# A change to a kernel

A Trainium2 kernel in raw Bass. Each change is traced through the code before it is run; then its result is given, and at the end why.

## The inputs

From the reference program:

~~~python
kernel_name = 'mk_dlrm_tower_d1_rec_r8_5e5980'
~~~

The reference program's inputs, by name, type and shape:

~~~text
r_dense_features: float32 [2048, 128]
ids: int32 [2048, 26]
tbl_0: float32 [1000, 128]
tbl_1: float32 [1250, 128]
tbl_2: float32 [12500, 128]
tbl_3: float32 [125000, 128]
tbl_4: float32 [1000, 128]
tbl_5: float32 [1000, 128]
tbl_6: float32 [12500, 128]
tbl_7: float32 [1250, 128]
tbl_8: float32 [1000, 128]
tbl_9: float32 [12500, 128]
tbl_10: float32 [12500, 128]
tbl_11: float32 [12500, 128]
tbl_12: float32 [1250, 128]
tbl_13: float32 [1000, 128]
tbl_14: float32 [12500, 128]
tbl_15: float32 [1250, 128]
tbl_16: float32 [12500, 128]
tbl_17: float32 [1000, 128]
tbl_18: float32 [12500, 128]
tbl_19: float32 [1250, 128]
tbl_20: float32 [1250, 128]
tbl_21: float32 [1250, 128]
tbl_22: float32 [1250, 128]
tbl_23: float32 [1000, 128]
tbl_24: float32 [1250, 128]
tbl_25: float32 [1000, 128]
W_top1: float32 [607, 512]
b_top1: float32 [512]
W_top2: float32 [512, 256]
b_top2: float32 [256]
W_top3: float32 [256, 1]
~~~

## The kernel

This version passes the check below.

~~~python
from contextlib import ExitStack
import concourse.bass as bass
from concourse import mybir
P = 128
ALU = mybir.AluOpType
ACT = mybir.ActivationFunctionType
F32 = mybir.dt.float32
I32 = mybir.dt.int32
U32 = mybir.dt.uint32
F32R = mybir.dt.float32r
VECTORS = 27
SPREAD = (1, 5, 6, 9, 14, 18, 24, 26, 2)
ORDER = [f for f in range(VECTORS) if f not in SPREAD] + list(SPREAD)
def dlrm_tower(nc, dense, ids, ids_by_round, tables, w1, w1_laid, w2, small_laid, out):
    B, D = dense.shape
    F = len(tables)
    N = F + 1
    H1, H2 = w1.shape[1], w2.shape[1]
    M1, M2 = H1 // P, H2 // P
    PAIRS = N * (N - 1) // 2
    R = 2 * P
    ROUNDS = B // R
    assert D == P and B % (2 * R) == 0 and w1.shape[0] == 2 * D + PAIRS and N == VECTORS
    PASSES = ROUNDS // 2
    Q = 4
    UNITS = 2
    QS = P // (UNITS * Q)
    COLS = 15
    JG = -(-COLS // Q)
    count = [min(JG, COLS - g * JG) for g in range(Q)]
    SECOND = 14
    merged = [(max(1, g * JG), min(12, g * JG + JG - 1) - max(1, g * JG) + 1) for g in range(Q)]
    PER_UNIT = Q * Q
    NA = ND = UNITS * PER_UNIT
    U = UNITS * 2
    NP = 32
    PAIR = 2 * N
    SLOT = 64
    assert QS * SLOT == 2 * 512 and PAIR <= SLOT
    NR = N - len(SPREAD)
    groups = [list(range(a, min(a + 4, NR))) for a in range(0, NR, 4)]
    NG = len(groups)
    X = len(SPREAD)
    V = tables[SPREAD[0] - 1].shape[0]
    KP = 125
    KH = 4
    KT = [tables[f - 1].shape[0] // KP for f in SPREAD]
    T0 = [sum(KT[:n]) for n in range(X + 1)]
    LONG, SHORT = max(KT), min(KT)
    assert all(tables[f - 1].shape[0] == KP * KT[n] for n, f in enumerate(SPREAD))
    PARTS = [{8: ((0, 4), (4, 4)), 10: ((0, 3), (3, 3), (6, 2), (8, 2))}[kt] for kt in KT]
    H0 = [sum(len(p) for p in PARTS[:n]) for n in range(X + 1)]
    H = H0[X]
    RING = 4
    NB = 3
    assert X == 9 and NG == 5 and H % RING == 0 and X % NB == 0
    with ExitStack() as ctx:
        def sb(name, shape, dt=F32):
            return ctx.enter_context(nc.sbuf_tensor(name, shape, dt))
        def ps(name, shape):
            return ctx.enter_context(nc.psum_tensor(name, shape, F32))
        def sem(name):
            return ctx.enter_context(nc.semaphore(name))
        ident = sb("ident", [P, P])
        idx_sb = sb("idx_sb", [P, 4, NR - 1], I32)
        idx = [idx_sb[:, v] for v in range(4)]
        rows = [sb(f"rows{u}", [P, NR, D]) for u in range(2)]
        vecs = [sb(f"vecs{s}", [P, 2, P, NP]) for s in range(2)]
        inter = sb("inter", [P, JG, P])
        x_hi = sb("x_hi", [P, JG + 1, R], F32R)
        x_lo = sb("x_lo", [P, JG + 1, R], F32R)
        w_hi = sb("w_hi", [P, JG + 1, H1], F32R)
        w_lo = sb("w_lo", [P, JG + 1, H1], F32R)
        w2_sb = sb("w2_sb", [P, M1, H2])
        small = sb("small", [P, M1 + 2 * M2])
        b1_sb, b2_sb, w3_sb = small[:, 0:M1], small[:, M1:M1 + M2], small[:, M1 + M2:]
        h1_sb = sb("h1_sb", [P, M1, R])
        h2_sb = h1_sb[:, 0:M2, :]
        w_dense1, w_dense2 = [w2_sb[:, m * (M1 // 2):(m + 1) * (M1 // 2), :].rearrange("p m n -> p (m n)") for m in range(2)]
        assert (M1 // 2) * H2 == H1
        ids_sb = sb("ids_sb", [P, NB, R], I32)
        ids_first = w2_sb[:].bitcast(I32)
        assert H2 == R
        y_wide = sb("y_wide", [P, 2 * R])
        y_sb = y_wide[0:1].rearrange("p (r n) -> p r n", r=2)
        unread = y_wide[64:P, 0:448]
        row_of_i = [inter[:, n, 0:kt].bitcast(I32) for n, kt in enumerate((LONG, SHORT))]
        mask_i = inter[:, 2, 0:JG].bitcast(I32)
        mask_f = inter[:, 3, 0:JG]
        t_hi = sb("t_hi", [P, T0[X], D], F32R)
        t_lo = sb("t_lo", [P, T0[X], D], F32R)
        mask = sb("mask", [P, JG], I32)
        onehot = [sb(f"onehot{n}", [P, KH, R], F32R) for n in range(RING)]
        W_PIECES = ((0, 2), (4, 5), (2, 4))
        FIRST_W, DENSE_W, LAST_W = range(X, X + 3)
        PIECES = [*range(X), FIRST_W, DENSE_W, LAST_W]
        N_PIECES = X + len(W_PIECES)
        SIZE = SHORT * D
        assert 8 * SIZE <= 2 * P * NP and SIZE == 2 * H1 == M1 * R and sorted(PIECES) == list(range(N_PIECES))
        def split_count(n):
            return PIECES.index(n) + 1
        def piece(n, hi):
            if n < X:
                return (t_hi if hi else t_lo)[0:KP, T0[n]:T0[n + 1]].rearrange("p t d -> p (t d)")
            a, b = W_PIECES[n - X]
            return (w_hi if hi else w_lo)[:, a:b, :].rearrange("p j n -> p (j n)")
        def staged_piece(n):
            if n < X:
                at = (n if n < 8 else (n - 8) * 2) * SIZE
                return vecs[1][:].rearrange("p t b n -> p (t b n)")[0:KP, at:at + KT[n] * D]
            if n == DENSE_W:
                return w_dense1
            return h1_sb[:].rearrange("p m r -> p (m r)")
        vec_ps = [ps(f"vec_ps{k}", [P, 512]) for k in range(2)]
        dots_ps = ps("dots_ps", [P, QS, SLOT])
        late_ps = ps("late_ps", [P, 2, 512])
        row_ps = late_ps[:, 0]
        row_of = {LONG: row_ps[:, 0:LONG], SHORT: row_ps[:, LONG:LONG + SHORT]}
        fetch_ps = late_ps[:, 1, 0:R]
        last_dots_ps = late_ps[:].rearrange("p k (s c) -> p (k s) c", c=SLOT)
        mlp_ps = [ps(f"mlp_ps{m}", [P, 512])[:, 0:R] for m in range(2)]
        ident_set = sem("ident_set")
        ident_made = sem("ident_made")
        rows_counted = sem("rows_counted")
        rows_cast = sem("rows_cast")
        ids_in = [sem(f"ids_in{n}") for n in range(NB)]
        ids_first_in = [sem(f"ids_first_in{n}") for n in range(2)]
        mask_begun = sem("mask_begun")
        mask_steps = sem("mask_steps")
        staged = [sem(f"staged{n}") for n in range(N_PIECES)]
        hi_made = sem("hi_made")
        lo_made = sem("lo_made")
        pads_zero = sem("pads_zero")
        dense_w_in = sem("dense_w_in")
        mlp_w_in = sem("mlp_w_in")
        dense_w_sum = sem("dense_w_sum")
        x_hi_made = sem("x_hi_made")
        x_lo_made = sem("x_lo_made")
        idx_in = [sem(f"idx_in{v}") for v in range(4)]
        dense_in = [sem(f"dense_in{u}") for u in range(2)]
        gathered = [[sem(f"gathered{u}_{k}") for k in range(NG)] for u in range(2)]
        tiles_begun = sem("tiles_begun")
        pauses_begun = sem("pauses_begun")
        pauses_made = sem("pauses_made")
        transposed = sem("transposed")
        vecs_by_act = sem("vecs_by_act")
        vecs_by_dve = sem("vecs_by_dve")
        compared = sem("compared")
        onehot_used = sem("onehot_used")
        fetched = sem("fetched")
        dots_done = sem("dots_done")
        inter_by_act = sem("inter_by_act")
        inter_by_dve = sem("inter_by_dve")
        quadrants_begun = sem("quadrants_begun")
        h1_done = sem("h1_done")
        relu1_done = sem("relu1_done")
        h2_done = sem("h2_done")
        relu2_done = sem("relu2_done")
        y_done = sem("y_done")
        y_kept = sem("y_kept")
        y_free = sem("y_free")
        out_written = [sem(f"out_written{r}") for r in range(2)]
        FIRST_TURNS = (1, 3, 4, 6, 7)
        def groups_of(tiles):
            return (tiles + 2) * NG
        def static(i):
            return isinstance(i, int)
        def items_made(i, r, k=0):
            return i * (2 * X) + (r + 1) * X + k
        def halves_made(i, r, k=0):
            return i * (2 * H) + (r + 1) * H + H0[k]
        def part_buffer(k, h):
            return onehot[(H0[k] + h) % RING]
        def first_loads(place, end=X):
            return len([k for k in range(NB + M1, end) if k % NB == place])
        def ids_count(i, r, k):
            if r < 0:
                return first_loads(k % NB, k + 1) * 16
            return i * (2 * (X // NB) * 16) + (first_loads(k % NB) + r * (X // NB) + k // NB + 1) * 16
        def passes(eng, step, last_step):
            step((0, 0), None)
            with eng.Fori(0, PASSES - 1) as i:
                step((i, 1), (i, 0))
                step((i + 1, 0), (i, 1))
            last_step(PASSES - 1)
        block = ctx.enter_context(nc.Block())
        @block.sync
        def _(sp):
            def load_idx(i, v):
                sp.dma_start(idx[v][:], ids[bass.ds(i * (4 * P) + v * P, P), :]).then_inc(idx_in[v], 16)
            def load_dense(i, v):
                u = v % 2
                sp.dma_start(rows[u][:, 0, :], dense[bass.ds(i * (4 * P) + v * P, P), :]).then_inc(dense_in[u], 16)
            def load_table(n):
                src = tables[SPREAD[n] - 1].rearrange("(p t) d -> p (t d)", t=KT[n])
                for a, b in ((0, 112), (112, KP)):
                    sp.dma_start(staged_piece(n)[a:b], src[a:b]).then_inc(staged[n], 16)
            def load_ids(i, r, k):
                r, k = r + k // X, k % X
                if r < 0:
                    sp.wait_ge(compared, H0[(k - NB if k - NB >= NB + M1 else k % NB) + 1])
                else:
                    done = halves_made(i, r) + H0[k - NB + 1] if k >= NB else halves_made(i, r) - H + H0[X + k - NB + 1]
                    sp.wait_ge(compared, done)
                sp.dma_start(ids_sb[0:KP, k % NB, :],
                             ids_by_round[bass.ds(i * 2 + r + 1, 1), k * R:(k + 1) * R].to_broadcast([KP, R])).then_inc(
                    ids_in[k % NB], 16)
            def load_first_ids(n, place, first, items):
                src = ids_by_round[0:1, first * R:(first + items) * R]
                sp.dma_start(place[0:KP].rearrange("p k n -> p (k n)"), src.to_broadcast([KP, items * R])).then_inc(
                    ids_first_in[n], 16)
            load_idx(0, 0)
            load_first_ids(0, ids_sb, 0, NB)
            load_table(0)
            load_table(1)
            load_first_ids(1, ids_first, NB, M1)
            load_table(2)
            load_dense(0, 0)
            load_idx(0, 1)
            load_table(3)
            for n in range(4, 8):
                load_table(n)
            for n in range(8, X):
                sp.wait_ge(lo_made, split_count((n - 8) * 2 + 1))
                load_table(n)
            sp.dma_start(staged_piece(FIRST_W), w1_laid[:, 0:2 * H1]).then_inc(staged[FIRST_W], 16)
            load_ids(0, -1, NB + M1)
            load_ids(0, -1, NB + M1 + 1)
            load_dense(0, 1)
            load_idx(0, 2)
            load_idx(0, 3)
            load_ids(0, -1, X)
            sp.wait_ge(compared, H0[NB + M1])
            sp.dma_start(staged_piece(DENSE_W), w1_laid[:, 4 * H1:5 * H1]).then_inc(staged[DENSE_W], 16)
            sp.dma_start(w_dense2, w1[D + PAIRS:2 * D + PAIRS, :]).then_inc(dense_w_in, 16)
            sp.dma_start(small[:], small_laid[:, :]).then_inc(mlp_w_in, 16)
            for k in range(X + 1, X + NB):
                load_ids(0, -1, k)
            def load_last_w1():
                sp.wait_ge(lo_made, split_count(FIRST_W))
                sp.dma_start(staged_piece(LAST_W), w1_laid[:, 2 * H1:4 * H1]).then_inc(staged[LAST_W], 16)
            def load_w2():
                sp.wait_ge(lo_made, split_count(DENSE_W))
                sp.dma_start(w2_sb[:], w2.rearrange("(m p) n -> p m n", p=P)).then_inc(mlp_w_in, 16)
            def refill(i, v):
                sp.wait_ge(transposed, i * (4 * NG) + groups_of(v + 1))
                load_dense(*((i, v + 2) if v < 2 else (i + 1, v - 2)))
                load_idx(i + 1, v)
            def write_y(i, r):
                sp.wait_ge(y_kept, i * 2 + r + 1)
                sp.dma_start(out[bass.ds((i * 2 + r) * R, R), :].rearrange("t o -> o t"), y_sb[:, r, :]).then_inc(
                    out_written[r], 16)
            def step(now, prev):
                i, r = now
                for k in range(NB, X + NB):
                    load_ids(i, r, k)
                    if k == 4:
                        refill(i, r * 2)
                    if k == 6:
                        if not prev:
                            load_last_w1()
                        refill(i, r * 2 + 1)
                        if not prev:
                            load_w2()
                if prev:
                    write_y(*prev)
            def last_step(i):
                write_y(i, 0)
                write_y(i, 1)
            for r in range(2):
                sp.sem_inc(out_written[r], 16)
            passes(sp, step, last_step)
            for r in range(2):
                sp.wait_ge(out_written[r], 16 + 16 * PASSES)
            for n in range(NB):
                sp.wait_ge(ids_in[n], 16 * (first_loads(n) + (ROUNDS - 1) * (X // NB) + 1))
            for v in range(2):
                sp.wait_ge(idx_in[v], 16 * (PASSES + 1))
        @block.gpsimd
        def _(pool):
            PAUSES = NR - 1
            def pause(i, v, n):
                if static(i) and i == 0 and v == 0 and n == 0:
                    pool.wait_ge(ident_made, 1)
                else:
                    pool.wait_ge(pauses_made, i * (4 * PAUSES) + v * PAUSES + n)
                pool.sem_inc(pauses_begun, 1)
                pool.memset(unread, 0.0).then_inc(pauses_made, 1)
            def gather_tile(i, v):
                pool.wait_ge(idx_in[v], i * 16 + 16)
                pool.wait_ge(transposed, i * (4 * NG) + groups_of(v - 1))
                pool.sem_inc(tiles_begun, 1)
                for k, group in enumerate(groups):
                    for s in group:
                        if ORDER[s]:
                            f = ORDER[s]
                            nc.gpsimd.indirect_dma_start(
                                out=rows[v % 2][:, s, :], out_offset=None, in_=tables[f - 1][:, :],
                                in_offset=bass.IndirectOffsetOnAxis(ap=idx[v][:, s - 1:s].bitcast(U32), axis=0),
                            ).then_inc(gathered[v % 2][k], 16)
                            pause(i, v, s - 1)
            for n, kt in enumerate((LONG, SHORT)):
                pool.iota(row_of_i[n], pattern=[[1, kt]], base=0, channel_multiplier=kt).then_inc(rows_counted, 1)
            pool.iota(mask_i, pattern=[[-1, JG]], base=0, channel_multiplier=1).then_inc(mask_begun, 1)
            pool.memset(ident[:], 1.0).then_inc(ident_set, 1)
            pool.wait_ge(ident_set, 1)
            pool.affine_select(out=ident[:], in_=ident[:], compare_op=ALU.is_equal, fill=0.0, base=0,
                               pattern=[[-1, P]], channel_multiplier=1).then_inc(ident_made, 1)
            for v in range(4):
                gather_tile(0, v)
            with pool.Fori(0, PASSES - 1) as i:
                for v in range(4):
                    gather_tile(i + 1, v)
        @block.tensor
        def _(pe):
            def transpose_rows(i, v, ks):
                u = v % 2
                for k in ks:
                    group = groups[k]
                    kk = v * NG + k
                    n_gathers = len([s for s in group if ORDER[s]])
                    pe.wait_ge(gathered[u][k], i * (32 * n_gathers) + (v // 2 + 1) * 16 * n_gathers)
                    if k == 0:
                        pe.wait_ge(dense_in[u], i * 32 + (v // 2 + 1) * 16)
                    freed = vecs_by_dve if kk % 2 else vecs_by_act
                    pe.wait_ge(freed, i * (2 * NG) + kk // 2 + 1)
                    for n, s in enumerate(group):
                        last = pe.transpose(vec_ps[kk % 2][:, n * P:(n + 1) * P], rows[u][:, s, :], ident[:])
                    last.then_inc(transposed, 1)
            def dots(i, v, u, place=dots_ps):
                vs = vecs[v // 2][:, v % 2]
                first = static(i) and i == 0 and v == 0
                if u == 0:
                    end = (v + 1) * NG
                    pe.wait_ge(vecs_by_act, i * (2 * NG) + (end + 1) // 2 + 1)
                    pe.wait_ge(vecs_by_dve, i * (2 * NG) + end // 2 + 1)
                    if v % 2 == 0:
                        pe.wait_ge(fetched, items_made(i, v // 2))
                    if first:
                        pe.wait_ge(pads_zero, 2)
                if place is last_dots_ps:
                    pe.wait_ge(fetched, items_made(i, v // 2))
                elif not (first and u == 0):
                    pe.wait_ge(inter_by_act, i * (4 * NA) + v * NA + u * PER_UNIT)
                    pe.wait_ge(inter_by_dve, i * (4 * ND) + v * ND + u * PER_UNIT)
                for h in range(2):
                    for n in range(QS):
                        b = u * UNITS * 2 * QS + h * 2 * QS + n * 2
                        last = pe.matmul(place[h * 64:h * 64 + 64, n, 0:PAIR],
                                         vs[:, b:b + 2, :].rearrange("p b f -> p (b f)"), vs[:, b:b + 2, 0:N],
                                         start=True, stop=True)
                    last.then_inc(dots_done, 1)
            def fetch(i, r, k):
                items, before = items_made(i, r, k), halves_made(i, r, k)
                for h, (a, n) in enumerate(PARTS[k]):
                    pe.wait_ge(compared, before + h + 1)
                    if h == 0 and not (static(items) and items == 0):
                        pe.wait_ge(fetched, items)
                    for t in range(a, a + n):
                        for part in (t_hi, t_lo):
                            last = pe.matmul(fetch_ps, part[0:KP, T0[k] + t, :], part_buffer(k, h)[0:KP, t - a, :],
                                             start=(t == 0 and part is t_hi),
                                             stop=(t == KT[k] - 1 and part is t_lo))
                    last.then_inc(onehot_used, 1)
            def layer1(i, r, *ms):
                parts = i * 8 + (r + 1) * 4
                for m in ms:
                    if m == 0:
                        pe.wait_ge(lo_made, N_PIECES)
                        pe.wait_ge(x_hi_made, parts)
                        if not (static(i) and i == 0 and r == 0):
                            pe.wait_ge(y_kept, i * 2 + r)
                    elif m >= 2:
                        pe.wait_ge(relu1_done, i * (2 * M1) + r * M1 + m - 1)
                    for at in range(3 * (JG + 1)):
                        if at < 2 * (JG + 1):
                            jj, w, x = at // 2, (w_hi, w_lo)[at % 2], x_hi
                        else:
                            jj, w, x = at - 2 * (JG + 1), w_hi, x_lo
                            if m == 0 and jj == 0:
                                pe.wait_ge(x_lo_made, parts)
                        last = pe.matmul(mlp_ps[m % 2], w[:, jj, m * P:(m + 1) * P], x[:, jj, :],
                                         start=(at == 0), stop=(at == 3 * (JG + 1) - 1))
                    last.then_inc(h1_done, 1)
            def layer2(i, r, m):
                if m == 0:
                    pe.wait_ge(mlp_w_in, 32)
                    pe.wait_ge(relu1_done, i * (2 * M1) + (r + 1) * M1)
                for k in range(M1):
                    last = pe.matmul(mlp_ps[m], w2_sb[:, k, m * P:(m + 1) * P], h1_sb[:, k, :],
                                     start=(k == 0), stop=(k == M1 - 1))
                last.then_inc(h2_done, 1)
            def layer3(i, r):
                pe.wait_ge(relu2_done, i * (2 * M2) + (r + 1) * M2)
                for k in range(M2):
                    last = pe.matmul(mlp_ps[0][0:1], w3_sb[:, k:k + 1], h2_sb[:, k, :],
                                     start=(k == 0), stop=(k == M2 - 1))
                last.then_inc(y_done, 1)
            def stay_busy(bank, n):
                for _ in range(n):
                    pe.transpose(bank[:, 0:P], ident[:], ident[:])
            pe.sem_inc(transposed, groups_of(0))
            def step(now, prev):
                i, r = now
                v = r * 2
                if prev:
                    transpose_rows(i, v, (0, 1))
                    fetch(i, r, 0)
                    transpose_rows(i, v, (2, 3, 4))
                    layer1(*prev, 0)
                else:
                    for k in range(X):
                        pe.wait_ge(lo_made, split_count(k))
                        fetch(0, -1, k)
                        if k == 1:
                            pe.wait_ge(ident_made, 1)
                        if k in FIRST_TURNS:
                            transpose_rows(i, v, (FIRST_TURNS.index(k),))
                dots(i, v, 0)
                if not prev:
                    fetch(i, r, 0)
                fetch(i, r, 1)
                if prev:
                    layer1(*prev, 1)
                else:
                    transpose_rows(i, v + 1, (0, 1))
                fetch(i, r, 2)
                dots(i, v, 1)
                if prev:
                    transpose_rows(i, v + 1, (0, 1))
                    layer1(*prev, 2)
                    layer1(*prev, 3)
                transpose_rows(i, v + 1, (2, 3, 4))
                fetch(i, r, 3)
                dots(i, v + 1, 0)
                fetch(i, r, 4)
                if prev:
                    layer2(*prev, 0)
                fetch(i, r, 5)
                dots(i, v + 1, 1)
                fetch(i, r, 6)
                if prev:
                    layer2(*prev, 1)
                fetch(i, r, 7)
                if prev:
                    layer3(*prev)
                fetch(i, r, 8)
            def last_step(i):
                transpose_rows(i, 2, range(NG))
                layer1(i, 0, 0)
                dots(i, 2, 0)
                layer1(i, 0, 1, 2)
                dots(i, 2, 1)
                transpose_rows(i, 3, (0, 1))
                layer1(i, 0, 3)
                transpose_rows(i, 3, (2,))
                layer2(i, 0, 0)
                stay_busy(late_ps[:, 1], 14)
                transpose_rows(i, 3, (3,))
                layer2(i, 0, 1)
                stay_busy(late_ps[:, 1], 4)
                transpose_rows(i, 3, (4,))
                dots(i, 3, 0)
                dots(i, 3, 1, last_dots_ps)
                layer3(i, 0)
                stay_busy(vec_ps[0], 20)
                layer1(i, 1, *range(M1))
                layer2(i, 1, 0)
                layer2(i, 1, 1)
                layer3(i, 1)
            step((0, 0), None)
            for i in range(PASSES - 1):
                step((i, 1), (i, 0))
                step((i + 1, 0), (i, 1))
            last_step(PASSES - 1)
        def copy_vecs(eng, copy, i, v, k, done):
            kk = v * NG + k
            a, n = groups[k][0], len(groups[k])
            eng.wait_ge(transposed, i * (4 * NG) + groups_of(0) + kk + 1)
            copy(vecs[v // 2][:, v % 2, :, a:a + n],
                 vec_ps[kk % 2][:, 0:n * P].rearrange("p (f b) -> p b f", f=n)).then_inc(done, 1)
        def products_of(q, a, n, place=dots_ps):
            o = q % 2 * N
            return place[q * 32:q * 32 + N, :, o + a:o + a + n].rearrange("p s j -> p j s")
        def inter_of(u, q, g, a, n):
            return inter[g * 32:g * 32 + N, a:a + n, u * (Q * QS) + q * QS:u * (Q * QS) + (q + 1) * QS]
        def in_turn(x):
            return x.rearrange("p (h s two) -> p h two s", two=2, s=QS)
        @block.scalar
        def _(act):
            def copy_fetched(i, r, *ks):
                for k in ks:
                    act.wait_ge(onehot_used, halves_made(i, r, k) + len(PARTS[k]))
                    nc.scalar.copy(vecs[(r + 1) % 2][:, :, :, NR + k],
                                   fetch_ps.rearrange("p (t b) -> p t b", t=2)).then_inc(fetched, 1)
            act.sem_inc(vecs_by_act, 1)
            def split(n):
                act.wait_ge(staged[n], 32 if n < X else 16)
                if n == DENSE_W:
                    act.wait_ge(dense_w_sum, 1)
                nc.scalar.copy(piece(n, True), staged_piece(n)).then_inc(hi_made, 1)
            def take_vectors(i, v, *ks):
                for k in ks:
                    assert (v * NG + k) % 2 == 0
                    copy_vecs(act, nc.scalar.copy, i, v, k, vecs_by_act)
            def zero_pads(s):
                nc.scalar.copy(vecs[s][:, :, :, N:], inter[:, 0:2, :].rearrange("p t (b o) -> p t b o", o=1).to_broadcast(
                    [P, 2, P, NP - N])).then_inc(pads_zero, 1)
            def take_products(i, v, u, place=dots_ps):
                if u == 0 and not (static(i) and i == 0 and v == 0):
                    act.wait_ge(x_lo_made, i * 8 + v * 2)
                for q in range(Q):
                    act.wait_ge(dots_done, i * (8 * UNITS) + v * 2 * UNITS + u * 2 + q // 2 + 1)
                    for g in range(Q):
                        nc.scalar.copy(inter_of(u, q, g, 0, count[g]),
                                       products_of(q, g * JG, count[g], place)).then_inc(inter_by_act, 1)
            def split_input(i, v):
                mine = slice((v % 2) * P, (v % 2 + 1) * P)
                nc.scalar.copy(x_hi[:, JG, mine].rearrange("p (h two s) -> p h two s", two=2, s=QS),
                               in_turn(vecs[v // 2][:, v % 2, :, 0])).then_inc(x_hi_made, 1)
                act.wait_ge(inter_by_act, i * (4 * NA) + (v + 1) * NA)
                act.wait_ge(inter_by_dve, i * (4 * ND) + (v + 1) * ND)
                nc.scalar.copy(x_hi[:, 0:JG, mine], inter[:]).then_inc(x_hi_made, 1)
            def rectify1(i, r, *ms):
                for m in ms:
                    if m == 0:
                        act.wait_ge(mlp_w_in, 32)
                    act.wait_ge(h1_done, i * (2 * M1) + r * M1 + m + 1)
                    nc.scalar.activation(h1_sb[:, m, :], mlp_ps[m % 2], ACT.Relu,
                                         bias=b1_sb[:, m:m + 1]).then_inc(relu1_done, 1)
            def rectify2(i, r, *ms):
                for m in ms:
                    act.wait_ge(h2_done, i * (2 * M2) + r * M2 + M2)
                    nc.scalar.activation(h2_sb[:, m, :], mlp_ps[m], ACT.Relu,
                                         bias=b2_sb[:, m:m + 1]).then_inc(relu2_done, 1)
            def step(now, prev):
                i, r = now
                v = r * 2
                if prev:
                    take_vectors(i, v, 0)
                    copy_fetched(i, r, 0)
                    take_vectors(i, v, 2, 4)
                    rectify1(*prev, 0)
                else:
                    for n in range(3):
                        split(n)
                    act.wait_ge(pads_zero, 1)
                    zero_pads(0)
                    for n in range(X):
                        copy_fetched(0, -1, n)
                        if n + 3 < X:
                            split(n + 3)
                        if n in FIRST_TURNS[::2]:
                            take_vectors(i, v, FIRST_TURNS.index(n))
                    act.wait_ge(lo_made, split_count(X - 1))
                    zero_pads(1)
                    act.wait_ge(pads_zero, 3)
                take_products(i, v, 0)
                if not prev:
                    copy_fetched(i, r, 0)
                copy_fetched(i, r, 1)
                if prev:
                    rectify1(*prev, 1)
                else:
                    split(FIRST_W)
                    take_vectors(i, v + 1, 1)
                copy_fetched(i, r, 2)
                take_products(i, v, 1)
                if prev:
                    take_vectors(i, v + 1, 1)
                    rectify1(*prev, 2, 3)
                else:
                    split(DENSE_W)
                split_input(i, v)
                take_vectors(i, v + 1, 3)
                copy_fetched(i, r, 3)
                take_products(i, v + 1, 0)
                copy_fetched(i, r, 4, 5)
                take_products(i, v + 1, 1)
                copy_fetched(i, r, 6)
                if prev:
                    rectify2(*prev, 0, 1)
                else:
                    split(LAST_W)
                split_input(i, v + 1)
                copy_fetched(i, r, 7, 8)
            def last_step(i):
                take_vectors(i, 2, 0, 2, 4)
                rectify1(i, 0, 0)
                take_products(i, 2, 0)
                rectify1(i, 0, 1, 2)
                take_products(i, 2, 1)
                take_vectors(i, 3, 1)
                rectify1(i, 0, 3)
                split_input(i, 2)
                take_vectors(i, 3, 3)
                rectify2(i, 0, 0, 1)
                take_products(i, 3, 0)
                take_products(i, 3, 1, last_dots_ps)
                split_input(i, 3)
                rectify1(i, 1, *range(M1))
                rectify2(i, 1, 0, 1)
            passes(act, step, last_step)
        @block.vector
        def _(dve):
            def compare(i, r, k, first=0, last=None):
                r, k = r + k // X, k % X
                before = halves_made(i, r, k)
                for h, (a, n) in list(enumerate(PARTS[k]))[first:last]:
                    home = ids_sb[0:KP, k % NB, :]
                    if r < 0 and k < NB + M1:
                        if k >= NB:
                            home = ids_first[0:KP, k - NB, :]
                        if h == 0:
                            dve.wait_ge(ids_first_in[k >= NB], 16)
                    elif h == 0:
                        dve.wait_ge(ids_in[k % NB], ids_count(i, r, k))
                    if not (static(before) and before + h < RING):
                        dve.wait_ge(onehot_used, before + h - RING + 1)
                    dve.tensor_tensor(
                        part_buffer(k, h)[0:KP, 0:n],
                        home.rearrange("p (o r) -> p o r", o=1).to_broadcast([KP, n, R]),
                        row_of[KT[k]][0:KP, a:a + n].rearrange("p (t o) -> p t o", o=1).to_broadcast([KP, n, R]),
                        ALU.is_equal).then_inc(compared, 1)
            dve.sem_inc(vecs_by_dve, 1)
            dve.wait_ge(rows_counted, 2)
            for n, kt in enumerate((LONG, SHORT)):
                dve.tensor_copy(row_of[kt], row_of_i[n]).then_inc(rows_cast, 1)
            dve.wait_ge(rows_cast, 2)
            def split(n):
                dve.wait_ge(hi_made, split_count(n))
                dve.tensor_tensor(piece(n, False), staged_piece(n), piece(n, True).bitcast(F32),
                                  ALU.subtract).then_inc(lo_made, 1)
            def make_mask():
                dve.wait_ge(mask_begun, 1)
                dve.tensor_copy(mask_f, mask_i).then_inc(mask_steps, 1)
                dve.wait_ge(mask_steps, 1)
                for g in range(Q):
                    mine = slice(g * 32, (g + 1) * 32)
                    dve.tensor_scalar(mask_f[mine], mask_f[mine], -float(g * (32 + JG) + SECOND // 2), None,
                                      ALU.add).then_inc(mask_steps, 1)
                dve.wait_ge(mask_steps, Q + 1)
                dve.tensor_tensor(mask_f, mask_f, mask_f, ALU.mult).then_inc(mask_steps, 1)
                dve.wait_ge(mask_steps, Q + 2)
                dve.tensor_scalar(mask[:], mask_f, 40.0, None, ALU.is_gt).then_inc(mask_steps, 1)
                dve.wait_ge(mask_steps, Q + 3)
                dve.memset(inter[:], 0.0).then_inc(pads_zero, 1)
            def sum_dense_weights():
                dve.wait_ge(dense_w_in, 16)
                dve.wait_ge(staged[DENSE_W], 16)
                dense_part = staged_piece(DENSE_W)
                dve.tensor_tensor(dense_part, dense_part, w_dense2, ALU.add).then_inc(dense_w_sum, 1)
            def take_vectors(i, v, *ks):
                for k in ks:
                    assert (v * NG + k) % 2 == 1
                    copy_vecs(dve, dve.tensor_copy, i, v, k, vecs_by_dve)
            def merge_products(i, v, u, place=dots_ps):
                for q in range(Q):
                    dve.wait_ge(inter_by_act, i * (4 * NA) + v * NA + u * PER_UNIT + (q + 1) * Q)
                    dve.sem_inc(quadrants_begun, 1)
                    for g, (c, n) in enumerate(merged):
                        a = c - g * JG
                        dve.copy_predicated(
                            inter_of(u, q, g, a, n),
                            mask[g * 32:g * 32 + N, a:a + n].rearrange("p (j s) -> p j s", s=1).to_broadcast([N, n, QS]),
                            products_of(q, c + SECOND, n, place)).then_inc(inter_by_dve, 1)
            def split_input(i, v):
                mine = slice((v % 2) * P, (v % 2 + 1) * P)
                dve.wait_ge(x_hi_made, i * 8 + v * 2 + 1)
                turned = [x[:, JG, mine].rearrange("p (h two s) -> p h two s", two=2, s=QS) for x in (x_hi, x_lo)]
                dve.tensor_tensor(turned[1], in_turn(vecs[v // 2][:, v % 2, :, 0]), turned[0].bitcast(F32),
                                  ALU.subtract).then_inc(x_lo_made, 1)
                dve.wait_ge(x_hi_made, i * 8 + v * 2 + 2)
                dve.tensor_tensor(x_lo[:, 0:JG, mine], inter[:], x_hi[:, 0:JG, mine].bitcast(F32),
                                  ALU.subtract).then_inc(x_lo_made, 1)
            def keep_y(i, r):
                dve.wait_ge(y_done, i * 2 + r + 1)
                dve.wait_ge(out_written[r], i * 16 + 16)
                dve.sem_inc(y_free, 1)
                dve.tensor_copy(in_turn(y_sb[:, r, :]),
                                mlp_ps[0][0:1].rearrange("p (h two s) -> p h two s", two=2, s=QS)).then_inc(y_kept, 1)
            def step(now, prev):
                i, r = now
                v = r * 2
                if prev:
                    take_vectors(i, v, 1, 3)
                    compare(i, r, 1)
                    compare(i, r, 2)
                else:
                    compare(0, -1, 0)
                    compare(0, -1, 1)
                    make_mask()
                    split(0)
                    for k in range(1, X):
                        split(k)
                        if k + 1 < X:
                            compare(0, -1, k + 1)
                        if k == 5:
                            take_vectors(i, v, 1)
                    take_vectors(i, v, 3)
                    compare(i, r, 0)
                    compare(i, r, 1)
                merge_products(i, v, 0)
                if not prev:
                    compare(i, r, 2)
                    take_vectors(i, v + 1, 0)
                    split(FIRST_W)
                compare(i, r, 3)
                if not prev:
                    sum_dense_weights()
                merge_products(i, v, 1)
                if prev:
                    take_vectors(i, v + 1, 0)
                else:
                    split(DENSE_W)
                take_vectors(i, v + 1, 2)
                split_input(i, v)
                take_vectors(i, v + 1, 4)
                compare(i, r, 4)
                compare(i, r, 5)
                merge_products(i, v + 1, 0)
                compare(i, r, 6)
                compare(i, r, 7)
                merge_products(i, v + 1, 1)
                compare(i, r, 8)
                split_input(i, v + 1)
                if not prev:
                    split(LAST_W)
                compare(i, r, 9)
                if prev:
                    keep_y(*prev)
            def last_step(i):
                take_vectors(i, 2, 1, 3)
                merge_products(i, 2, 0)
                merge_products(i, 2, 1)
                take_vectors(i, 3, 0, 2)
                split_input(i, 2)
                take_vectors(i, 3, 4)
                merge_products(i, 3, 0)
                merge_products(i, 3, 1, last_dots_ps)
                keep_y(i, 0)
                split_input(i, 3)
                keep_y(i, 1)
            passes(dve, step, last_step)
TABLES = [f"tbl_{f}" for f in range(26)]
INPUTS = ["r_dense_features", "ids", *TABLES, "W_top1", "b_top1", "W_top2", "b_top2", "W_top3"]
def columns_of_pairs():
    pairs = {}
    for c in range(15):
        for i in range(VECTORS):
            if 0 < (i - c) % VECTORS <= 13:
                pairs[i, c] = c
            elif 1 <= c <= 12 and i != c + 14:
                pairs[i, c] = c + 14
    assert len({frozenset(p) for p in ((i, j) for (i, _), j in pairs.items())}) == len(pairs) == 351
    return pairs
def lay_out_w1(w1):
    import numpy as np
    n, d = VECTORS, 128
    laid = np.zeros((128, 5, w1.shape[1]), w1.dtype)
    for (i, c), j in columns_of_pairs().items():
        g, jj = divmod(c, 4)
        a, b = sorted((ORDER[i], ORDER[j]))
        laid[32 * g + i, jj] = w1[d + a * n - a * (a + 1) // 2 + b - a - 1]
    laid[:, 4] = w1[:d]
    return laid.reshape(128, -1)
def kernel(**inputs):
    import numpy as np
    import concourse.bacc as bacc
    from concourse.bass_utils import run_bass_kernel_spmd
    nc = bacc.Bacc("TRN2", target_bir_lowering=False, num_devices=1, dynamic_dma_scratch_size=2048)
    given = {name: np.ascontiguousarray(inputs[name]) for name in INPUTS}
    given["W_top1_laid"] = lay_out_w1(given["W_top1"])
    given["small_laid"] = np.concatenate([given[name].reshape(-1, 128).T for name in ("b_top1", "b_top2", "W_top3")], axis=1)
    ids = given["ids"]
    given["ids"] = np.concatenate([ids, ids[:256]])[:, [f - 1 for f in ORDER[1:VECTORS - len(SPREAD)]]]
    by_item = np.concatenate([ids, ids[:256]])[:, [f - 1 for f in SPREAD]]
    given["ids_by_round"] = by_item.reshape(-1, 256, len(SPREAD)).transpose(0, 2, 1).reshape(-1, len(SPREAD) * 256)
    given = {name: np.ascontiguousarray(a) for name, a in given.items()}
    arrays, aps = {}, {}
    for name, a in given.items():
        arrays[f"in_{name}"] = a
        aps[name] = nc.dram_tensor(f"in_{name}", a.shape, mybir.dt.from_np(a.dtype), kind="ExternalInput").ap()
    batch = aps["r_dense_features"].shape[0]
    out = nc.dram_tensor("out", (batch, 1), F32, kind="ExternalOutput").ap()
    dlrm_tower(nc, aps["r_dense_features"], aps["ids"], aps["ids_by_round"], [aps[t] for t in TABLES], aps["W_top1"],
               aps["W_top1_laid"], aps["W_top2"], aps["small_laid"], out)
    r = run_bass_kernel_spmd(nc, [arrays], core_ids=[0])
    return r.results[0]["out"]
~~~

## The check

Each version is built for the chip and then run in the instruction-level simulator with its race detector on. The run must end, and the outputs must be finite and agree with the reference within bounds. A version can fail by a data race, a semaphore race, a deadlock, NaN or inf, wrong values, a read of memory that it has not written, or a refusal by the build. The simulator fills memory that was never written with NaN and refuses most reads of bytes that still belong to an earlier tile.

## Change 1, to the kernel above

~~~diff
--- before.py
+++ after.py
@@ -9,7 +9,7 @@
 U32 = mybir.dt.uint32
 F32R = mybir.dt.float32r
 VECTORS = 27
-SPREAD = (1, 5, 6, 9, 14, 18, 24, 26, 2)
+SPREAD = (1, 5, 6, 9, 14, 18, 24, 26, 2, 8)
 ORDER = [f for f in range(VECTORS) if f not in SPREAD] + list(SPREAD)
 def dlrm_tower(nc, dense, ids, ids_by_round, tables, w1, w1_laid, w2, small_laid, out):
     B, D = dense.shape
@@ -51,9 +51,9 @@
     PARTS = [{8: ((0, 4), (4, 4)), 10: ((0, 3), (3, 3), (6, 2), (8, 2))}[kt] for kt in KT]
     H0 = [sum(len(p) for p in PARTS[:n]) for n in range(X + 1)]
     H = H0[X]
-    RING = 4
-    NB = 3
-    assert X == 9 and NG == 5 and H % RING == 0 and X % NB == 0
+    RING = 3
+    NB = 2
+    assert X == 10 and NG == 5 and H % RING == 0 and X % NB == 0
     with ExitStack() as ctx:
         def sb(name, shape, dt=F32):
             return ctx.enter_context(nc.sbuf_tensor(name, shape, dt))
@@ -432,19 +432,20 @@
                     layer1(*prev, 3)
                 transpose_rows(i, v + 1, (2, 3, 4))
                 fetch(i, r, 3)
+                fetch(i, r, 4)
                 dots(i, v + 1, 0)
-                fetch(i, r, 4)
+                fetch(i, r, 5)
                 if prev:
                     layer2(*prev, 0)
-                fetch(i, r, 5)
+                fetch(i, r, 6)
                 dots(i, v + 1, 1)
-                fetch(i, r, 6)
+                fetch(i, r, 7)
                 if prev:
                     layer2(*prev, 1)
-                fetch(i, r, 7)
+                fetch(i, r, 8)
                 if prev:
                     layer3(*prev)
-                fetch(i, r, 8)
+                fetch(i, r, 9)
             def last_step(i):
                 transpose_rows(i, 2, range(NG))
                 layer1(i, 0, 0)
@@ -573,17 +574,17 @@
                     split(DENSE_W)
                 split_input(i, v)
                 take_vectors(i, v + 1, 3)
-                copy_fetched(i, r, 3)
+                copy_fetched(i, r, 3, 4)
                 take_products(i, v + 1, 0)
-                copy_fetched(i, r, 4, 5)
+                copy_fetched(i, r, 5, 6)
                 take_products(i, v + 1, 1)
-                copy_fetched(i, r, 6)
+                copy_fetched(i, r, 7)
                 if prev:
                     rectify2(*prev, 0, 1)
                 else:
                     split(LAST_W)
                 split_input(i, v + 1)
-                copy_fetched(i, r, 7, 8)
+                copy_fetched(i, r, 8, 9)
             def last_step(i):
                 take_vectors(i, 2, 0, 2, 4)
                 rectify1(i, 0, 0)
@@ -685,48 +686,54 @@
                 if prev:
                     take_vectors(i, v, 1, 3)
                     compare(i, r, 1)
-                    compare(i, r, 2)
+                    compare(i, r, 2, 0, 1)
                 else:
                     compare(0, -1, 0)
-                    compare(0, -1, 1)
+                    compare(0, -1, 1, 0, 1)
                     make_mask()
                     split(0)
                     for k in range(1, X):
+                        compare(0, -1, k, 1, RING)
                         split(k)
+                        compare(0, -1, k, RING)
                         if k + 1 < X:
-                            compare(0, -1, k + 1)
+                            compare(0, -1, k + 1, 0, 1)
                         if k == 5:
                             take_vectors(i, v, 1)
                     take_vectors(i, v, 3)
                     compare(i, r, 0)
-                    compare(i, r, 1)
+                    compare(i, r, 1, 0, 1)
                 merge_products(i, v, 0)
                 if not prev:
-                    compare(i, r, 2)
+                    compare(i, r, 1, 1)
+                    compare(i, r, 2, 0, 1)
                     take_vectors(i, v + 1, 0)
                     split(FIRST_W)
+                    sum_dense_weights()
+                compare(i, r, 2, 1)
                 compare(i, r, 3)
-                if not prev:
-                    sum_dense_weights()
                 merge_products(i, v, 1)
                 if prev:
                     take_vectors(i, v + 1, 0)
                 else:
                     split(DENSE_W)
                 take_vectors(i, v + 1, 2)
+                compare(i, r, 4, 0, 1)
                 split_input(i, v)
                 take_vectors(i, v + 1, 4)
-                compare(i, r, 4)
+                compare(i, r, 4, 1)
                 compare(i, r, 5)
                 merge_products(i, v + 1, 0)
                 compare(i, r, 6)
-                compare(i, r, 7)
+                compare(i, r, 7, 0, 1)
                 merge_products(i, v + 1, 1)
-                compare(i, r, 8)
+                compare(i, r, 7, 1)
                 split_input(i, v + 1)
                 if not prev:
                     split(LAST_W)
+                compare(i, r, 8)
                 compare(i, r, 9)
+                compare(i, r, 10)
                 if prev:
                     keep_y(*prev)
             def last_step(i):
~~~

### Trace

1. The hunks in order.
 - `SPREAD` gains field 8. X goes 9 to 10 and NR 18 to 17, changing `rows`, `idx_sb`, `t_hi`, `t_lo`, `staged` and the piece numbers.
 - `RING` goes 4 to 3 and `NB` 3 to 2. This touches `onehot`, `ids_sb`, `ids_in` and the assert on X.
 - Tensor queue: the fetches of a steady round shift and item 9 is added (`fetch_ps`, `onehot_used`).
 - Scalar queue: `copy_fetched` is regrouped to items 3..9 (`fetched`, `vecs`).
 - Vector queue: compares are cut into halves around splits and merges, `sum_dense_weights()` moves earlier, and `compare(i, r, 10)` is added (`compared`, `ids_in`, `dense_w_sum`).
 - No hunk touches the sync block.

2. Shapes. `SIZE == 2 * H1 == M1 * R` with SIZE = 8*128 = 1024 gives H1 = 512, M1 = 4 and R = 256; H2 = R gives M2 = 2. The staging offset `(n - 8) * 2` leaves two slots to a table of 10 tiles. The row count of field 8's table, `tbl_7`, is printed: 1250. With eight tables of KT 8 and one of 10, the old H was 16+4 = 20, a multiple of 4. Field 8 thus has KT 10, H = 24 and `H % RING` is 0; KT 8 would give 22 and trip the assert. The new RING fits KT 10. NR = 17 gives groups of 4, 4, 4, 4 and 1, so NG = 5 holds.

3. Does SBUF still fit? Bytes per partition: ident 512, idx_sb 256, rows 17408, vecs 65536, inter 2048, x_hi and x_lo 10240, w_hi and w_lo 20480, w2_sb 4096, small 32, h1_sb 4096, ids_sb 2048, y_wide 2048, t_hi and t_lo 86016, mask 16, onehot 12288. The sum is 227120. The Trainium skill gives 224 KiB active, 229376, less the descriptor scratch; the kernel sets that to 2048, leaving 227328. The margin is 208 bytes. It fits on this arithmetic, though any unseen reserve of the builder is not in the sum.

4. Staging of table 9. It sits at 2*SIZE and spans 1280 elements, over slots 2 and 3. `sp.wait_ge(lo_made, split_count((n - 8) * 2 + 1))` is split_count(3) = 4, so pieces 2 and 3 have been read by then. Table 8 waits for 2 and covers slots 0 and 1. `zero_pads(1)` waits for split_count(9) = 10 before it overwrites `vecs[1]`. This closes.

5. Ring of three, prologue. Global half number is 2k+h for k < 8. For k = 1, h = 1 is half 3, waiting for `onehot_used` >= 1; that is item 0's first half, which the tensor queue does after `lo_made` >= 1 from `split(0)`, earlier on the vector queue. For k = 5, h = 1 is half 11, waiting for 9: item 4's first half, needing `split(4)`, also earlier. Then `compare(0, -1, 6, 0, 1)` is half 12, waiting for 10, item 4's second half. No cycle arises from the ring up to here.

6. Which ids reach the prologue compares? `load_first_ids(0, ids_sb, 0, NB)` brings items 0 and 1. `load_first_ids(1, ids_first, NB, M1)` brings items 2..5 into `w2_sb`. From NB + M1 = 6 on, `compare` takes `ids_sb` and waits on `dve.wait_ge(ids_in[k % NB], ids_count(i, r, k))`. With X = 10, items 6, 7, 8 and 9 need such loads. Previously NB + M1 was 7 and X was 9, so only items 7 and 8 did.

7. Which of those are loaded? The sync queue runs `load_ids(0, -1, NB + M1)` and `load_ids(0, -1, NB + M1 + 1)`: items 6 and 7. They wait for `compared` >= H0[1] = 2 and H0[2] = 4, which the vector queue meets. The next ids load is `load_ids(0, -1, X)`, turned by `r, k = r + k // X, k % X` into r = 0, k = 0, which is the next round's item 0. Later come `range(X + 1, X + NB)`, that is 11 only, and the steady loop. Is there any other load of items 8 and 9 for r = -1? Every other call in the block has r >= 0, or k >= X at r = -1. There is none.

8. The values at the stop. `compare(0, -1, 8, 0, 1)` is issued in the trip k = 7. `ids_count(0, -1, 8)` is `first_loads(0, 9) * 16`: k = 6 and 8 are counted, giving 32. `ids_in[0]` holds 16, from item 6. The only next increment of `ids_in[0]` in sync order is the load for X.
 That load has k = 0 < NB, so `done = halves_made(0, 0) - H + H0[X + 0 - NB + 1]` = 24 - 24 + H0[9] = 20. The vector queue has produced H0[8] = 16 halves, all of items 0..7. Reaching 20 needs all four halves of item 8.
 Sync waits for `compared` >= 20 with 16 there; vector waits for `ids_in[0]` >= 32 with 16 there. Each needs the other.

9. Could another engine supply either count? `compared` is incremented only by the `tensor_tensor` in `compare`, on the vector queue. `ids_in` is incremented only in `load_ids`, on the sync queue. Both queues are blocked, so the cycle is closed on every schedule. The tensor queue then stops in `fetch(0, -1, 8)`, and Scalar after it in `copy_fetched` of item 8.

10. Does anything fault before that point? Item 6 overwrites `ids_sb` slot 0 after `compared` >= 2, when both halves of item 0 are done. Item 7 overwrites slot 1 after 4. `compare(0, -1, 6)` waits for `first_loads(0, 7) * 16` = 16, exactly item 6's load, and item 7 likewise on `ids_in[1]`. Buffers of `onehot` are reused only after `onehot_used`, per step 5. The two operands of the new half compares are SBUF ids and PSUM row numbers, one PSUM input each, as the skill's limit for VectorE requires. No race is found before the stop.

11. Remaining places, briefly. `sum_dense_weights()` needs `dense_w_in` and `staged[DENSE_W]`, which sync issues after the blocked load; it is never reached. The tensor and Scalar lists match for items 3..9: `fetch` 3, 4, then 5, 6, 7, 8, 9 against `copy_fetched` 3, 4, then 5, 6, then 7, then 8, 9. The closing wait `16 * (first_loads(n) + ...)` also counts two first loads per slot where one is issued.

12. Weighing. The missing first loads of items 8 and 9 form a certain cycle between sync and vector in the prologue, before any output is written. The 208-byte SBUF margin is the only earlier risk, and it closes on the printed numbers. The forecast is a deadlock: `ids_in[0]` stays at 16 against 32, and `compared` at 16 against 20.

Verdict before the run: it deadlocks (chance of passing: 3 in 100).

### Result

The version deadlocked.

~~~text
DeadlockException: Deadlock detected!
simulate(): machine quiescent with 8 timeline(s) still parked — deadlock:
  Core 0: SP waits for DVE, DVE waits for SP.
  The program has branches, so an instruction said to be still to come may never run.
  Core 0: SP is stuck at I-88 (DMACopy, kernel.py:205): compared (Sem153) is 16 and must be >= 20. DVE I-6029 (TensorTensor, kernel.py:621) would add 1, but comes 1 instruction after I-6028, where DVE is stuck; 81 more instructions would add to it.
  Core 0: DVE is stuck at I-6028 (EventSemaphore, just before kernel.py:621): ids_in0 (Sem104) is 16 and must be >= 32. SP I-88 (DMACopy, kernel.py:205) would add 16, but SP is stuck at it; 15 more instructions would add to it.
  Core 0: PL is stuck at I-717 (EventSemaphore, just before kernel.py:297): transposed (Sem150) is 15 and must be >= 20. PE I-1684 (Matmult, kernel.py:328) would add 1, but comes 114 instructions after I-1554, where PE is stuck; 74 more instructions would add to it.
  Core 0: PE is stuck at I-1554 (EventSemaphore, just before kernel.py:361): lo_made (Sem124) is 8 and must be >= 9. DVE I-6035 (TensorTensor, kernel.py:633) would add 1, but comes 4 instructions after I-6028, where DVE is stuck; 4 more instructions would add to it.
  Core 0: ACT is stuck at I-5281 (TensorCopy, kernel.py:495): onehot_used (Sem154) is 16 and must be >= 20. PE I-1560 (Matmult, kernel.py:361) would add 1, but comes 6 instructions after I-1554, where PE is stuck; 175 more instructions would add t
~~~

## Trying a fix

Steps 6 to 9 found it: SP at I-88 is the `load_ids(0, -1, X)` load, wanting `compared` 20 over 16; DVE at I-6028 is item 8's compare, wanting `ids_in0` 32 over 16. A repair can issue the first loads of items 8 and 9 before it. The message is cut in the ACT line.

~~~diff
--- before.py
+++ after.py
@@ -230,5 +230,6 @@
             load_idx(0, 2)
             load_idx(0, 3)
-            load_ids(0, -1, X)
+            for k in range(NB + M1 + 2, X + 1):
+                load_ids(0, -1, k)
             sp.wait_ge(compared, H0[NB + M1])
             sp.dma_start(staged_piece(DENSE_W), w1_laid[:, 4 * H1:5 * H1]).then_inc(staged[DENSE_W], 16)
~~~

Items 8 and 9 wait for `compared` 14 and 16, both reached without them, and raise `ids_in` 0 and 1 to 32 as `ids_count` expects. Item 10 then waits for 20 and brings slot 0 to 48; the closing counts also agree. Each overwrite follows the slot's last compare. No space is added. The unrun steady rounds with a ring of three could hide another fault, but their counts trace without a cycle, so a pass is expected. Chance of passing: 87 in 100.

The patched version passed the check.

The run confirms that the two added loads break the wait and that no later fault shows in the check; the patched version was not run on a chip. The patch cures the fault and keeps the whole change. The `DENSE_W`, `w_dense2` and `small` loads stand behind item 10's wait for `compared` 20, though their own wait asks only for H0[6] = 12; change 1 had already put them there, and the patch does not alter that.

## Why change 1 failed

The rule comes from the code: each of the two counts has a single producing queue, and each producer was blocked on the other's count, so no schedule frees them. The passing kernel was protected because NB + M1 was 7 and X was 9, so the two loads written out, of items 7 and 8, were all that remained. A chip would hang too, by the same waits (not run).

The trace in hindsight. Steps 6 to 8 decided it, and the message bears out their numbers.

Step 9 is false where "The tensor queue then stops in `fetch(0, -1, 8)`": the message puts PE at `lo_made` 8 against 9, the `pe.wait_ge(lo_made, split_count(k))` ahead of that call.

Step 3 rested on the builder's unseen reserves. The built program settles that the asserts held and that space sufficed. The closing-wait mismatch of step 11 goes in the patched version, where each slot gets two first loads.

To carry over. When a change alters the buffer count or item count of a prefetch ring, list each item that a consumer waits for in the prologue and match it to an issued load, especially where loads are written out one by one instead of as a loop up to the count.
